# A change to a kernel

A Trainium2 kernel in raw Bass. Each change is traced through the code before it is run; then its result is given, and at the end why.

## The inputs

From the reference program:

~~~python
kernel_name = 'mk_sandwich_d1_jaxref_r4_3a0c24'
~~~

The reference program's inputs, by name, type and shape:

~~~text
L0_attn_x: float32 [16, 1024, 256]
L0_attn_Wq: float32 [256, 256]
L0_attn_Wk: float32 [256, 256]
L0_attn_Wv: float32 [256, 256]
L0_attn_Wo: float32 [256, 256]
L0_attn_lambda_q1: float32 [8]
L0_attn_lambda_k1: float32 [8]
L0_attn_lambda_q2: float32 [8]
L0_attn_lambda_k2: float32 [8]
L0_attn_subln_g: float32 [16]
L0_ffn_gate_w: float32 [32, 256]
L0_ffn_gate_b: float32 [32]
L0_ffn_w1: float32 [32, 257, 1024]
L0_ffn_w2: float32 [32, 1025, 256]
~~~

## The kernel

This version passes the check below. Parts that the changes do not touch are left out, as marked.

~~~python
import math
from contextlib import ExitStack
import numpy as np
import concourse.bass as bass
from concourse import mybir
F32 = mybir.dt.float32
BF16 = mybir.dt.bfloat16
ALU = mybir.AluOpType
ACT = mybir.ActivationFunctionType
AX = mybir.AxisListType
P = 128
S, D = 1024, 256
HEADS, HD = 16, 8
QKH = 2 * HEADS
VD = 2 * HD
EXPERTS, HIDDEN, TOPK = 32, 1024, 8
TILES = S // P
KC = D // P
HALF = S // 2
PARTS = 3
PAIR = 2
STACK_BUFS = 4
QUAD = 4
PRODUCTS = 6 * HD
SCORE_ROW, TRY_ROW = 0, 64
LAMBDA_INIT = 0.8 - 0.6 * math.exp(-0.3 * 12)
SCALE = HD ** -0.5
# ... lines 28 to 30 left out
def stack_loads(queue, q_scr, k_scr, first_head, q_stack, k_stack, loaded):
    heads_q = q_scr[bass.ds(first_head, QUAD)].rearrange("h r d s -> (r d) h s")
    heads_k = k_scr[bass.ds(first_head, QUAD)].rearrange("h r d s -> (r d) h s")
    for first_row in (SCORE_ROW, TRY_ROW):
        row = first_row
        for parts in (3, 2, 1):
            rows = parts * HD
            queue.dma_start(q_stack[row:row + rows].rearrange("r pair c s -> r (pair c) s"),
                            heads_q[0:rows]).then_inc(loaded, 16)
            row += rows
        row = first_row
# ... lines 42 to 47 left out
def hinted(nc, eng, first, end, slot=None):
    head = {} if slot is None else {eng.engine: slot}
    return nc.Fori(first, end, engines=(eng.engine,), hint_back_edge=True, head_slot=head)
class Build:
    def __init__(self, nc, io, batches, ctx):
        self.nc, self.io, self.B = nc, io, batches
        def shared(name, shape):
            return ctx.enter_context(nc.sbuf_tensor(name, shape, F32))
# ... lines 56 to 71 left out
    def project(self):
        nc, io, B = self.nc, self.io, self.B
        CHUNKS = 2 * KC
        RING = CHUNKS
        pairs = B // 2
        with ExitStack() as ctx:
            def sb(name, shape, dt=F32):
                return ctx.enter_context(nc.sbuf_tensor("pr_" + name, shape, dt))
            def sem(name):
                return ctx.enter_context(nc.semaphore("pr_" + name))
# ... lines 82 to 96 left out
            ps_t = ctx.enter_context(nc.psum_tensor("pr_ps_t", [P, 2, HALF], F32))
# ... lines 98 to 100 left out
            ones_set, stacks_loaded = sem("ones_set"), sem("stacks_loaded")
# ... lines 102 to 114 left out
            def batches(eng, slot, drain):
# ... lines 116 to 128 left out
            def _(sp):
# ... lines 130 to 137 left out
                for h in range(P // VD):
                    sp.dma_start(self.gain[h * VD:(h + 1) * VD], io["subln_g"].rearrange("(d o) -> d o", o=1)).then_inc(
# ... lines 140 to 147 left out
                sp.wait_ge(ones_set, 1)
                row = SCORE_ROW + PRODUCTS
                sp.dma_start(self.k_stack[row:row + PARTS].rearrange("r u pair c s -> r (u pair c) s"),
                             ones[:].unsqueeze(1).to_broadcast([PARTS, QUAD * STACK_BUFS, S])).then_inc(later_loaded, 16)
# ... lines 152 to 186 left out
            def _(pool):
# ... lines 188 to 190 left out
                nc.gpsimd.memset(ones[:], 1.0).then_inc(ones_set, 1)
                pool.wait_ge(pool_set, 3)
                pool.wait_ge(ones_set, 1)
                pool.sem_inc(part3_done, 2)
                def scale(m):
                    pool.wait_ge(var_done, m + 1)
                    nc.gpsimd.tensor_tensor(var[:], mean_var[:, :, 1], eps[:], ALU.add).then_inc(pool_step, 1)
# ... lines 198 to 202 left out
                    nc.gpsimd.tensor_tensor(shift[:], mean_var[:, :, 0], rstd[:], ALU.mult).then_inc(pool_step, 1)
                    pool.wait_ge(pool_step, 3 * m + 3)
                    nc.gpsimd.tensor_tensor(bias[:], zeros[:], shift[:], ALU.subtract).then_inc(rstd_done, 1)
                def add(c, ch):
                    pool.wait_ge(products_done, c + 2 - ch % 2 + 2)
                    out = rotated[:, ch // 2, ch % 2]
                    nc.gpsimd.tensor_tensor(out, out, from_odd[:, ch % 2], ALU.add if ch % 2 else ALU.subtract).then_inc(
# ... lines 210 to 214 left out
                def slot(n, i, u, ch, has, more, more2):
# ... lines 216 to 230 left out
                batches(pool, slot, drain)
            @block.scalar
            def _(act):
                act.sem_inc(t_copied, 2)
                act.sem_inc(v_copied, 2)
                for u in range(2):
                    act.sem_inc(v_stored[u], 16)
                for j in range(RING):
                    act.sem_inc(parts_stored[j], 16 * PARTS)
                def normalise(m, u):
# ... lines 241 to 243 left out
                    for t in range(TILES):
                        last = nc.scalar.activation(xn[:, t], x_in[:, u, t], ACT.Identity, bias=bias[:, t:t + 1],
                                                    scale=rstd[:, t:t + 1])
                    last.then_inc(xn_ready, 1)
                def copy_transposed(m, u, j):
# ... lines 249 to 251 left out
                    nc.scalar.copy(xn_t[:, u, j % KC, (j // KC) * HALF:(j // KC + 1) * HALF], ps_t[:, j % 2]).then_inc(
                        t_copied, 1)
                def first_part(c, n, ch):
                    act.wait_ge(add_done, c + 1 + 2)
                    act.wait_ge(parts_stored[ch], 16 * PARTS * (n + 1))
                    nc.scalar.copy(parts[:, ch, 0], rotated[:, ch // 2, ch % 2]).then_inc(part1_done, 1)
                def second_part(c, ch):
                    act.wait_ge(rest_done, c + 1 + 2)
                    nc.scalar.copy(parts[:, ch, 1], rest[:, ch % 2]).then_inc(part2_done, 1)
                def slot(n, i, u, ch, has, more, more2):
# ... lines 262 to 273 left out
                    nc.scalar.copy(v_view[:, 2 * ch:2 * ch + 2, :],
# ... lines 275 to 285 left out
                batches(act, slot, drain)
            @block.vector
            def _(dve):
                dve.sem_inc(products_done, 2)
                dve.sem_inc(add_done, 2)
                dve.sem_inc(rest_done, 2)
                def statistics(m, i, u):
                    dve.wait_ge(x_loaded[u], 16 * (i + 1))
                    if not (isinstance(m, int) and m == 0):
                        dve.wait_ge(var_done, m)
                    for t in range(TILES):
                        last = nc.vector.bn_stats(stats[:, t], x_in[:, u, t])
                    last.then_inc(dve_step, 1)
                    dve.wait_ge(dve_step, m + 1)
                    if not (isinstance(m, int) and m == 0):
                        dve.wait_ge(rstd_done, m)
                    dve.sem_inc(passed, 1)
                    for t in range(TILES):
                        last = nc.vector.bn_aggr(mean_var[:, t], stats[:, t])
                    last.then_inc(var_done, 1)
# ... lines 306 to 310 left out
                def slot(n, i, u, ch, has, more, more2):
# ... lines 312 to 315 left out
                    first, second = (from_odd[:, 0], from_odd[:, 1]) if ch % 2 else (rotated[:, ch // 2, 0],
# ... lines 317 to 319 left out
                    nc.vector.tensor_tensor(first, ps_q[:, ch % 2], (sin if ch % 2 else cos)[:], ALU.mult)
                    if ch % 2 == 0 and has(4):
                        dve.wait_ge(rest_done, c - 2 + 2)
                    nc.vector.tensor_tensor(second, ps_q[:, ch % 2], (cos if ch % 2 else sin)[:], ALU.mult).then_inc(
# ... lines 324 to 335 left out
                batches(dve, slot, drain)
            @block.tensor
            def _(pe):
                pe.sem_inc(v_done, 8)
                pe.wait_ge(const_loaded, 16 * CONSTS)
                def transposes(m, banks):
                    pe.wait_ge(xn_ready, m + 1)
                    for j in banks:
                        pe.wait_ge(t_copied, 4 * m + j - 1 + 2)
                        for t in range(4):
                            last = nc.tensor.transpose(ps_t[:, j % 2, t * P:(t + 1) * P],
                                                       xn[:, 4 * (j // KC) + t, (j % KC) * P:(j % KC + 1) * P], ident[:])
                        last.then_inc(t_done, 1)
                def slot(n, i, u, ch, has, more, more2):
# ... lines 350 to 354 left out
                    for half in range(2):
                        for k in range(KC):
                            last = nc.tensor.matmul(
                                ps_q[:, ch % 2, half * HALF:(half + 1) * HALF], w[:, k, ch // KC, cols],
                                xn_t[:, u, k, half * HALF:(half + 1) * HALF], start=(k == 0), stop=(k == KC - 1))
                    last.then_inc(q_done, 1)
                    if ch >= 2 and more:
                        transposes(n + 1, (0, 1) if ch == 2 else (2, 3))
                    pe.wait_ge(v_copied, c - 1 + 2)
                    for j in range(2):
                        t = 2 * ch + j
                        for k in range(KC):
                            last = nc.tensor.matmul(
                                ps_v[:, ch % 2, j * D:(j + 1) * D], xn_t[:, u, k, t * P:(t + 1) * P], w[:, k, 2, :],
                                start=(k == 0), stop=(k == KC - 1))
                    last.then_inc(v_done, 1)
                transposes(0, range(4))
                batches(pe, slot, lambda: None)
    def attend(self):
        nc, io, B = self.nc, self.io, self.B
        quads = B * QKH // QUAD
        BUFS = STACK_BUFS
        AHEAD = 1
        GROUPS = 2 * TILES
        LAG = 2
        HEAD = 8
        HALVES = 2 * 2 * GROUPS
        SLOTS = 3
        E_BUFS = 16
        E_GROUPS = E_BUFS // QUAD
        TRIES = QUAD * TILES
        SIDE = TRIES // 2
        BLK = 32
        BLOCKS = HALF // BLK
        loops = quads // BUFS - 1
        PE_HEAD, ACT_HEAD, DVE_HEAD = 200, 160, 176
        with ExitStack() as ctx:
            def sb(name, shape, dt=F32):
                return ctx.enter_context(nc.sbuf_tensor("at_" + name, shape, dt))
# ... lines 394 to 407 stand in the diff
            out = sb("out", [P, 2, HALF // 2])
            lam_in, lam_prod = sb("lam_in", [P, 4, HD]), sb("lam_prod", [P, 2, HD])
            lam_dot, lam_exp, neg_lam = sb("lam_dot", [P, 2]), sb("lam_exp", [P, 2]), sb("neg_lam", [P, 1])
            ps_e = ctx.enter_context(nc.psum_tensor("at_ps_e", [P, SLOTS, HALF], F32))
            ps_m = ctx.enter_context(nc.psum_tensor("at_ps_m", [P, 2, S], F32))
            ps_o = ctx.enter_context(nc.psum_tensor("at_ps_o", [P, HALF], F32))
            lam_loaded, lam_dots, lam_exps = sem("lam_loaded"), sem("lam_dots"), sem("lam_exps")
            lam_done, lam_step, ones_set, largest_set = sem("lam_done"), sem("lam_step"), sem("ones_set"), sem("largest_set")
            stacks_loaded = [sem(f"stacks_loaded{u}") for u in range(BUFS)]
            rows_loaded = [[sem(f"rows_loaded{c}{u}") for u in range(BUFS)] for c in range(2)]
            v_loaded = [sem(f"v_loaded{u}") for u in range(BUFS)]
            scores_done, exp_done, sums_done, sums_read = (sem("scores_done"), sem("exp_done"), sem("sums_done"),
                                                           sem("sums_read"))
            tries_done, max_done, max_turned, split_done = (sem("tries_done"), sem("max_done"), sem("max_turned"),
# ... lines 422 to 429 stand in the diff
                return {BUFS * HALVES - 2: 0, BUFS * HALVES - 1: 2}.get(at, at % SLOTS)
            def scores_since(u, j):
                return {0: 2, 1: 4, BUFS * HALVES - 2: 2, BUFS * HALVES - 1: 4}.get(HALVES * u + j, SLOTS)
            @block.sync
            def _(sp):
                for j, name in enumerate(("lambda_q1", "lambda_k1", "lambda_q2", "lambda_k2")):
                    sp.dma_start(lam_in[:, j], io[name].unsqueeze(0).to_broadcast([P, HD])).then_inc(lam_loaded, 16)
                def load_stacks(n, u):
                    stack_loads(sp, self.q_scr, self.k_scr, QUAD * n, q_stack[:, u], k_stack[:, u], stacks_loaded[u])
                def load_rows(n, u, c):
                    sp.wait_ge(split_done, 2 * n + c + 1)
                    maxima = self.max_scr[bass.ds(2 * n + c, 1)]
                    by_block = maxima.rearrange("o r pair (t g q) -> g (o pair t) r q", t=TILES, q=BLK)
                    for g in range(P // BLK):
                        sp.dma_start(by_block[g], parts[BLK * g:BLK * g + SIDE]).then_inc(max_stored, 16)
                    sp.wait_ge(max_stored, 16 * (P // BLK) * (2 * n + c + 1))
                    row = SCORE_ROW + PRODUCTS
# ... lines 447 to 454 stand in the diff
                        rows = self.attn_scr[bass.ds(2 * VD * n + VD * (g // 2), VD)]
                        columns = rows[:, (g % 2) * HALF:(g % 2 + 1) * HALF]
                        sp.dma_start(columns.rearrange("v (s c) -> s v c", s=2),
                                     out[32 * g:32 * g + 32, u % 2]).then_inc(out_stored[u % 2], 16)
                def turn(n, u, load, rows):
# ... lines 460 to 469 stand in the diff
                    load_v(u, u)
                    for c in range(2):
                        load_rows(u, u, c)
                with hinted(nc, sp, 0, loops) as i:
                    for u in range(BUFS):
                        turn(BUFS * i + u, u, True, True)
                for u in range(BUFS):
                    turn(BUFS * loops + u, u, False, u < BUFS - AHEAD)
                for u in range(2):
# ... lines 479 to 485 stand in the diff
                pool.wait_ge(ones_set, ONES)
                def split(h, base):
                    pool.wait_ge(max_turned, h + 1)
                    nc.gpsimd.tensor_tensor(negated[:], zeros[:], largest_t[:], ALU.subtract).then_inc(pool_step, 1)
                    if not (isinstance(h, int) and h == 0):
                        pool.wait_ge(max_stored, 16 * (P // BLK) * h)
                    nc.gpsimd.tensor_tensor(parts[:, 0], zeros[:], largest_t[:], ALU.subtract).then_inc(pool_step, 1)
                    pool.wait_ge(pool_step, base + 2)
                    nc.gpsimd.tensor_tensor(rest[:], negated[:], parts[:, 0], ALU.subtract).then_inc(pool_step, 1)
                    pool.wait_ge(pool_step, base + 3)
                    nc.gpsimd.tensor_tensor(parts[:, 1], rest[:], zeros[:], ALU.add).then_inc(pool_step, 1)
# ... lines 497 to 522 stand in the diff
                        nc.gpsimd.tensor_tensor(square[:, :, 0:width], square[:, :, 0:width], square[:, :, width:2 * width],
                                                ALU.add).then_inc(pool_step, 1)
                        step, width = step + 1, width // 2
                    pool.wait_ge(pool_step, base + step)
                    nc.gpsimd.tensor_tensor(mean_eps[:], square[:, :, 0], both[:], ALU.add).then_inc(pool_step, 1)
                    pool.wait_ge(pool_step, base + step + 1)
                    nc.gpsimd.tensor_tensor(rms[:], mean_eps[:], minus_half[:], ALU.pow).then_inc(pool_step, 1)
                    pool.wait_ge(pool_step, base + step + 2)
                    nc.gpsimd.tensor_tensor(attn_t[:].rearrange("p b s v -> p s b v"),
                                            attn[:].rearrange("p (s b) v -> p s b v", s=2),
                                            rms[:].rearrange("p (s b) -> p s b", s=2).unsqueeze(3).to_broadcast(
                                                [P, 2, BLOCKS // 2, VD]),
                                            ALU.mult).then_inc(attn_done, 1)
                def turn(n, rows, base):
                    if rows:
                        for c in range(2):
                            split(2 * (n + AHEAD) + c, base)
                            base = base + SPLIT_STEPS
                    finish(n, base)
                for h in range(2 * AHEAD):
                    split(h, SPLIT_STEPS * h)
                pool.wait_ge(lam_done, 1)
                start, steps = 2 * AHEAD * SPLIT_STEPS, 2 * SPLIT_STEPS + FINISH_STEPS
                with hinted(nc, pool, 0, loops) as i:
                    for u in range(BUFS):
                        turn(BUFS * i + u, True, start + steps * (BUFS * i + u))
                for u in range(BUFS):
                    n = BUFS * loops + u
                    turn(n, u < BUFS - AHEAD, start + steps * n - 2 * SPLIT_STEPS * max(0, u - (BUFS - AHEAD)))
            @block.scalar
            def _(act):
# ... lines 554 to 574 stand in the diff
                    dve.wait_ge(tries_done, TRIES * m + j + 1)
                    nc.vector.reduce_max(largest[:, u % 2, j // SIDE, j % SIDE:j % SIDE + 1], ps_m[:, j % 2], AX.X).then_inc(max_done, 1)
                def turn_maxima(m, u, c):
                    dve.wait_ge(max_done, TRIES * m + SIDE * (c + 1) + 2)
# ... lines 579 to 587 stand in the diff
                    nc.vector.transpose(out[:, u % 2], attn_t[:].rearrange("p b s v -> p (b s v)")).then_inc(out_done, 1)
                def period(n, u, g, tries, rows=True, last_quad=True, this_quad=True):
                    if tries:
                        maximum(n + AHEAD, u + AHEAD, 2 * g)
                    if g == 0 and rows:
# ... lines 593 to 604 stand in the diff
                    maximum(0, 0, j)
                    if j % SIDE == SIDE - 1:
                        turn_maxima(0, 0, j // SIDE)
                dve.wait_ge(lam_loaded, 64)
                for j in range(2):
                    last = nc.vector.tensor_tensor(lam_prod[:, j], lam_in[:, 2 * j], lam_in[:, 2 * j + 1], ALU.mult)
                last.then_inc(lam_step, 1)
                dve.wait_ge(lam_step, 1)
                nc.vector.reduce_sum(lam_dot[:], lam_prod[:], AX.X).then_inc(lam_dots, 1)
# ... lines 614 to 625 stand in the diff
                        turn(BUFS * i + u, u, True, True, True)
                for u in range(BUFS):
                    turn(BUFS * loops + u, u, u < BUFS - AHEAD, u + 1 < BUFS - AHEAD, u < BUFS - AHEAD)
            @block.tensor
            def _(pe):
                pe.sem_inc(sums_done, E_GROUPS)
                for u in range(BUFS):
                    pe.sem_inc(stacks_loaded[u], 16 * STACK_DMAS)
                def score(n, u, j):
                    c, kt, pair, half = j // 32, j // QUAD % TILES, j // 2 % 2, j % 2
                    rows = slice(SCORE_ROW, SCORE_ROW + PRODUCTS + PARTS)
                    pe.wait_ge(exp_done, HALVES * n + j + 1 - scores_since(u, j) + SLOTS)
                    nc.tensor.matmul(ps_e[:, bank(u, j)],
                                     k_stack[rows, u, pair, c, kt * P:(kt + 1) * P],
                                     q_stack[rows, u, pair, c, half * HALF:(half + 1) * HALF],
                                     start=True, stop=True, tile_position=(SCORE_ROW, 0)).then_inc(scores_done, 1)
                def weighted_sums(i, u, g, columns):
                    n = BUFS * i + u
                    c, kt = g // TILES, g % TILES
                    if g == 0:
                        pe.wait_ge(v_loaded[u], 16 * (i + 1))
                    if kt == 0:
# ... lines 648 to 656 stand in the diff
                        last.then_inc(sums_done, 1)
                def attempt(m, u, j, half):
                    c, pair, t = j // SIDE, j % SIDE // TILES, j % TILES
                    rows = slice(TRY_ROW, TRY_ROW + PRODUCTS)
                    if half == 0:
                        pe.wait_ge(max_done, TRIES * m + j + 1)
                    last = nc.tensor.matmul(ps_m[:, j % 2, half * HALF:(half + 1) * HALF],
                                            q_stack[rows, u, pair, c, t * P:(t + 1) * P],
                                            k_stack[rows, u, pair, c, half * HALF:(half + 1) * HALF],
                                            start=True, stop=True, tile_position=(TRY_ROW, 0))
                    if half == 1:
                        last.then_inc(tries_done, 1)
                def period(i, u, g, tries, last_quad=True, this_quad=True):
                    n = BUFS * i + u
                    i2, u2 = i + (u + AHEAD) // BUFS, (u + AHEAD) % BUFS
                    if g % TILES == 0 and this_quad:
                        pe.wait_ge(rows_loaded[g // TILES][u], 16 * (i + 1))
                    if g == 0 and tries:
                        pe.wait_ge(stacks_loaded[u2], 16 * STACK_DMAS * (i2 + 1))
                    for x in range(QUAD):
                        done = (g - LAG) % GROUPS
                        columns = {(0, False): slice(0, HALF // 2), (2, False): slice(HALF // 2, HALF),
                                   (2, True): slice(0, HALF)}.get((x, done % TILES == 0))
                        if columns is not None:
                            if g >= LAG and this_quad:
                                weighted_sums(i, u, done, columns)
                            elif g < LAG and last_quad:
                                weighted_sums(i - (u == 0), (u - 1) % BUFS, done, columns)
                        if this_quad:
                            score(n, u, QUAD * g + x)
                        if tries:
                            attempt(n + AHEAD, u2, 2 * g + x // 2, x % 2)
# ... lines 689 to 693 left out
                for g in range(HEAD):
                    period(0, 0, g, True, last_quad=False)
                def turn(i, u, tries, next_tries, next_quad):
                    for g in range(HEAD, GROUPS):
                        period(i, u, g, tries)
                    for g in range(HEAD if next_quad else LAG):
                        period(i + (u + 1) // BUFS, (u + 1) % BUFS, g, next_tries, this_quad=next_quad)
                with hinted(nc, pe, 0, loops, slot=PE_HEAD) as i:
                    for u in range(BUFS):
                        turn(i, u, True, True, True)
                for u in range(BUFS):
                    turn(loops, u, u < BUFS - AHEAD, u + 1 < BUFS - AHEAD, u + 1 < BUFS)
    def route(self):
# ... lines 707 to 713 left out
        TRANSPOSES, MERGES = 4, 3
        TURN_USES = TURN * TRANSPOSES + 2 * MERGES
        with ExitStack() as ctx:
            def sb(name, shape, dt=F32):
                return ctx.enter_context(nc.sbuf_tensor("ro_" + name, shape, dt))
            def sem(name):
                return ctx.enter_context(nc.semaphore("ro_" + name))
# ... lines 721 to 723 left out
            attn = sb("attn", [P, 2, KC, S])
# ... lines 725 to 740 left out
            ps_t = ctx.enter_context(nc.psum_tensor("ro_ps_t", [P, 2, HALF], F32))
# ... lines 742 to 755 left out
            def rounds(eng, one):
                for u in range(TURN):
                    one(0, u, True, u >= 1, u >= 2, False)
                if turns > 1:
                    with hinted(nc, eng, 1, turns) as i:
# ... lines 761 to 764 left out
            def uses_before(i, u):
                if isinstance(i, int) and i == 0:
                    return TRANSPOSES * max(0, u - 2)
                in_turn = TRANSPOSES * u + MERGES * (u // 2)
                if isinstance(i, int) and i == turns:
                    in_turn = (0, TRANSPOSES, 2 * TRANSPOSES + MERGES, 2 * TRANSPOSES + MERGES)[u]
                return TURN_USES * i - 2 * TRANSPOSES - 2 * MERGES + in_turn
            def bank(i, u, use):
                return (use + (0 if isinstance(i, int) and i == 0 else u // 2 * MERGES)) % 2
            @block.sync
            def _(sp):
                for u in range(2):
                    sp.dma_start(attn[:, u], self.attn_scr[u * D:(u + 1) * D].rearrange("(k p) s -> p k s", p=P)).then_inc(
                        attn_loaded[u], 16)
                    sp.dma_start(x_in[:, u], x[u]).then_inc(x_loaded[u], 16)
                def one(i, u, y, norm, turn, gate, more=True):
                    n = TURN * i + u
                    if y and more:
                        sp.wait_ge(y_done, BANKS * (n + 1))
                        sp.dma_start(attn[:, u % 2], self.attn_scr[bass.ds((n + 2) * D, D)].rearrange(
# ... lines 785 to 819 left out
            def _(pool):
# ... lines 821 to 825 left out
                for u in range(2):
                    pool.sem_inc(x1_stored[u], 16)
                def one(i, u, y, norm, turn, gate):
                    n = TURN * i + u
                    steps = 7 * n - 1 if norm else 0
                    def scale(side, links):
                        tiles = slice(side * SIDE, (side + 1) * SIDE)
                        pool.wait_ge(y_var_done, 2 * n + side + 1)
                        nc.gpsimd.tensor_tensor(y_var[:, tiles], y_mv[:, tiles, 1], eps[:, tiles], ALU.add).then_inc(pool_step, 1)
# ... lines 835 to 838 left out
                        nc.gpsimd.tensor_tensor(y_shift[:, tiles], y_mv[:, tiles, 0], y_rstd[:, tiles], ALU.mult).then_inc(
# ... lines 840 to 846 left out
                    if norm:
                        pool.wait_ge(x_var_done, n)
                        nc.gpsimd.tensor_tensor(x_var[:], x_mv[:, :, 1], eps[:], ALU.add).then_inc(pool_step, 1)
# ... lines 850 to 852 left out
                    if y:
                        scale(1, steps)
                        pool.wait_ge(x_loaded[u % 2], 16 * (2 * i + u // 2 + 1))
                        for side in range(2):
                            tiles = slice(side * SIDE, (side + 1) * SIDE)
                            pool.wait_ge(z_done, 2 * n + side + 1 + 2)
                            nc.gpsimd.tensor_tensor(x1[:, u % 2, tiles], x1[:, u % 2, tiles], x_in[:, u % 2, tiles],
                                                    ALU.add).then_inc(x1_done, 1)
                rounds(pool, one)
            @block.scalar
            def _(act):
                act.wait_ge(pool_set, 4)
                act.sem_inc(t_copied, 2)
                act.sem_inc(z_done, 2)
                def one(i, u, y, norm, turn, gate):
# ... lines 868 to 870 left out
                    end = TRANSPOSES if turn else 0
                    def norm_y(side):
                        act.wait_ge(y_rstd_done, 2 * n + side + 1)
                        for t in range(side * SIDE, (side + 1) * SIDE):
                            out = nc.scalar.activation(x1[:, u % 2, t], ps_y[:, t], ACT.Identity, bias=y_bias[:, t:t + 1],
                                                       scale=y_rstd[:, t:t + 1])
# ... lines 877 to 880 left out
                    if turn:
                        if not (isinstance(i, int) and i == 0):
                            act.wait_ge(logits_done, 2 * i - 1 + u // 2)
                        for j in range(TRANSPOSES):
                            act.wait_ge(t_done, use + j + 1)
                            nc.scalar.copy(xn_t[:, u % 2, j % KC, (j // KC) * HALF:(j // KC + 1) * HALF],
                                           ps_t[:, bank(i, u, j)]).then_inc(t_copied, 1)
                    if merge:
                        act.wait_ge(t_done, use + end + 1)
                        nc.scalar.copy(picked_t[:].rearrange("p t e -> p (t e)"), ps_t[:, bank(i, u, end)]).then_inc(t_copied, 1)
                    if y:
                        norm_y(1)
                    if merge:
                        act.wait_ge(t_done, use + end + 2)
                        nc.scalar.copy(merged[:], ps_t[0:ROWS, bank(i, u, end + 1), 0:D]).then_inc(t_copied, 1)
                        act.wait_ge(t_done, use + end + 3)
# ... lines 897 to 899 left out
                    if gate and u % 2 == 0:
                        act.wait_ge(max_done, q + 1)
                        nc.scalar.activation(weights[:], logits[:], ACT.Exp, bias=neg_max[:], accum_out=total[:]).then_inc(
# ... lines 903 to 905 left out
            def _(dve):
                nc.vector.tensor_scalar(wo[:].rearrange("p k n -> p (k n)"), wo_in[:].rearrange("p k n -> p (k n)"),
                                        gain[:], math.sqrt(VD) * (1.0 - LAMBDA_INIT), ALU.mult, ALU.mult).then_inc(wo_done, 1)
                for j in range(2):
                    dve.sem_inc(picked_stored[j], 16)
                def one(i, u, y, norm, turn, gate):
# ... lines 912 to 914 left out
                    def y_statistics(side):
                        for bank in range(side * BANKS // 2, (side + 1) * BANKS // 2):
                            dve.wait_ge(y_done, BANKS * n + bank + 1)
# ... lines 918 to 921 left out
                        dve.sem_inc(passed, 1)
# ... lines 923 to 927 left out
                    if gate and u % 2 == 1:
# ... lines 929 to 936 left out
                        nc.vector.scalar_tensor_tensor(out=picked[:, u // 2], in0=others[:], scalar=inv_total[:],
                                                       in1=weights[:], op0=ALU.mult, op1=ALU.mult).then_inc(picked_done, 1)
                    if norm:
# ... lines 940 to 945 left out
                        dve.sem_inc(passed, 1)
# ... lines 947 to 951 left out
                    if gate and u % 2 == 0:
                        dve.wait_ge(logits_done, q + 1)
                        nc.vector.tensor_scalar(logits[:], ps_l[0:ROWS], gate_b[:], None, ALU.add).then_inc(logits_read, 1)
                        dve.wait_ge(logits_read, q + 1)
                        dve.sem_inc(passed, 1)
                        nc.vector.max(out=top[:], in_=logits[:]).then_inc(gate_step, 1)
                        dve.wait_ge(gate_step, 4 * q + 1)
                        nc.vector.tensor_scalar(neg_max[:], top[:, 0:1], -1.0, None, ALU.mult).then_inc(max_done, 1)
# ... lines 960 to 969 left out
            def _(pe):
                pe.wait_ge(wo_done, 1)
                def one(i, u, y, norm, turn, gate):
# ... lines 973 to 975 left out
                    end = TRANSPOSES if turn else 0
                    ring = [ps_t[:, bank(i, u, k)] for k in range(TRANSPOSES + MERGES)]
                    def project(banks):
                        for bank in banks:
                            pe.wait_ge(z_done, 2 * n + bank // 2 + 1)
# ... lines 981 to 997 left out
                    if merge:
                        pe.wait_ge(picked_done, q + 1)
                        pe.wait_ge(t_copied, use + end + 1)
                        pe.sem_inc(pe_passed, 1)
# ... lines 1002 to 1017 left out
                    if merge:
                        pe.wait_ge(t_copied, use + end + 1 + 2)
# ... lines 1020 to 1026 left out
                    if merge:
                        pe.wait_ge(t_copied, use + end + 2 + 2)
                        pe.sem_inc(pe_passed, 1)
# ... lines 1030 to 1034 left out
    def experts(self):
# ... lines 1036 to 1039 left out
        with ExitStack() as ctx:
            def sb(name, shape, dt=F32):
                return ctx.enter_context(nc.sbuf_tensor("ex_" + name, shape, dt))
            def sem(name):
                return ctx.enter_context(nc.semaphore("ex_" + name))
# ... lines 1045 to 1051 left out
            ps_t = ctx.enter_context(nc.psum_tensor("ex_ps_t", [P, JC, P], F32))
            ps_o = ctx.enter_context(nc.psum_tensor("ex_ps_o", [P, HALF], F32))
# ... lines 1054 to 1087 left out
            def _(act):
                for u in range(2):
                    act.sem_inc(stored[u], 64)
# ... lines 1091 to 1104 left out
            def _(dve):
                dve.sem_inc(o_copied, 1)
                with hinted(nc, dve, 0, quads // 2) as i:
                    for u in range(2):
# ... lines 1109 to 1114 left out
                        nc.vector.tensor_copy(out[:, u], ps_o[:, 0:D]).then_inc(o_copied, 1)
            @block.tensor
            def _(pe):
# ... lines 1118 to 1122 left out
                with hinted(nc, pe, 0, quads // 2) as i:
                    for u in range(2):
# ... lines 1125 to 1127 left out
                        for half in range(2):
                            cols = slice(half * HALF, (half + 1) * HALF)
                            for k in range(KC + 1):
                                for j in range(4):
                                    out_j = ps_h[32 * j:32 * j + 32, cols]
                                    if k < KC:
                                        last = nc.tensor.matmul(out_j, tokens[:, u, k, j], w1[u][:, j, k, cols],
                                                                start=(k == 0), stop=False, tile_position=(0, 32 * j))
                                    else:
                                        last = nc.tensor.matmul(out_j, own[:, u, j], b1[:, cols], start=False, stop=True,
# ... lines 1138 to 1140 left out
                        for k in range(JC):
                            last = nc.tensor.transpose(ps_t[:, k], hidden[:, k * P:(k + 1) * P], ident[:])
# ... lines 1143 to 1146 left out
                        for k in range(JC + 1):
                            for j in range(4):
                                out_j = ps_o[32 * j:32 * j + 32, 0:D]
                                if k < JC:
                                    last = nc.tensor.matmul(out_j, hidden_t[:, k, 32 * j:32 * j + 32], w2[u][:, j, k],
                                                            start=(k == 0), stop=False, tile_position=(0, 32 * j))
                                else:
                                    last = nc.tensor.matmul(out_j, own[:, u, j], b2[:], start=False, stop=True,
                                                            tile_position=(0, 32 * j))
                        last.then_inc(o_done, 1)
    def scatter(self):
        nc, io, B = self.nc, self.io, self.B
        BUFS = 4
        RING = 4
        SIDE = TILES // 2
        with ExitStack() as ctx:
            def sb(name, shape, dt=F32):
                return ctx.enter_context(nc.sbuf_tensor("sc_" + name, shape, dt))
            def sem(name):
                return ctx.enter_context(nc.semaphore("sc_" + name))
# ... lines 1167 to 1173 left out
            ps = ctx.enter_context(nc.psum_tensor("sc_ps", [P, RING, SIDE, D], F32))
# ... lines 1175 to 1223 left out
            def _(pool):
# ... lines 1225 to 1231 left out
                def scale(m, k):
# ... lines 1233 to 1250 left out
            def _(act):
# ... lines 1252 to 1256 left out
                with hinted(nc, act, 0, turns) as i:
                    for k in range(UNITS):
# ... lines 1259 to 1262 left out
                        for t in range(SIDE):
                            last = nc.scalar.activation(out[:, u, t0 + t], ps[:, k % RING, t], ACT.Identity,
# ... lines 1265 to 1267 left out
            def _(dve):
                nc.vector.memset(expert_out[EXPERTS:P // 2], 0.0).then_inc(cleared[0], 1)
                nc.vector.memset(picked[EXPERTS:P // 2], 0.0).then_inc(cleared[0], 1)
                def statistics(m, k):
                    if not (isinstance(m, int) and m == 0):
                        dve.wait_ge(var_done, m)
                    for t in range(SIDE):
                        dve.wait_ge(y_done, SIDE * m + t + 2 - t % 2)
                        last = nc.vector.bn_stats(stats[:, t], ps[:, k % RING, t])
# ... lines 1277 to 1279 left out
                    for t in range(SIDE):
                        last = nc.vector.bn_aggr(mean_var[:, k % RING, t], stats[:, t])
# ... lines 1282 to 1349 left out
~~~

## The check

Each version is built for the chip and then run in the instruction-level simulator with its race detector on. The run must end, and the outputs must be finite and agree with the reference within bounds. A version can fail by a data race, a semaphore race, a deadlock, NaN or inf, wrong values, a read of memory that it has not written, or a refusal by the build. The simulator fills memory that was never written with NaN and refuses most reads of bytes that still belong to an earlier tile.

## Change 1, to the kernel above

~~~diff
--- before.py
+++ after.py
@@ -394,14 +394,15 @@
             def sem(name):
                 return ctx.enter_context(nc.semaphore("at_" + name))
             q_stack, k_stack = self.q_stack, self.k_stack
-            v = sb("v", [P, BUFS, 2, 2 * VD * TILES])
+            v = sb("v", [P, BUFS, 2, 3 * VD * TILES])
             e = sb("e", [P, E_BUFS, HALF])
             largest, largest_t = sb("largest", [P, 2, 2, BLK]), sb("largest_t", [P, BLK])
             zeros, negated, rest = sb("zeros", [P, BLK]), sb("negated", [P, BLK]), sb("rest", [P, BLK])
             parts = sb("parts", [P, PARTS, BLK], BF16)
-            sums_t = sb("sums_t", [P, 2, BLOCKS, BLK])
-            scaled_s1, both = sb("scaled_s1", [P, BLOCKS]), sb("both", [P, BLOCKS])
-            normed, attn_t = sb("normed", [P, 2, BLOCKS, VD]), sb("attn_t", [P, BLOCKS // 2, 2, VD])
+            sums, totals = sb("sums", [P, 2, HALF]), sb("totals", [P, 2, BLK])
+            crossed, crossed_t = sb("crossed", [P, HALF + BLK]), sb("crossed_t", [P, HALF + BLK])
+            second, both = sb("second", [P, BLOCKS, VD]), sb("both", [P, BLOCKS])
+            attn_t = sb("attn_t", [P, BLOCKS // 2, 2, VD])
             attn, square = sb("attn", [P, BLOCKS, VD]), sb("square", [P, BLOCKS, VD])
             mean_eps, rms = sb("mean_eps", [P, BLOCKS]), sb("rms", [P, BLOCKS])
             sixteen_eps, minus_half = sb("sixteen_eps", [P, BLOCKS]), sb("minus_half", [P, BLOCKS])
@@ -422,8 +423,12 @@
                                                             sem("split_done"))
             max_stored, attn_done, out_done = sem("max_stored"), sem("attn_done"), sem("out_done")
             out_stored, pool_step = [sem("out_stored0"), sem("out_stored1")], sem("pool_step")
-            ONES = 4
-            SPLIT_STEPS, FINISH_STEPS = 4, 14
+            ONES = 6
+            SPLIT_STEPS, FINISH_STEPS = 4, 11
+            DVE_HEAD_PERIODS, TURN_SUMS, TURN_OUT = 12, 5, 11
+            COPY_AT = QUAD * LAG - 1
+            TOTAL_DMAS = 2 * QUAD
+            crossed_done, totals_moved, sums_turned = sem("crossed_done"), sem("totals_moved"), sem("sums_turned")
             block = ctx.enter_context(nc.Block())
             def bank(u, j):
                 at = HALVES * u + j
@@ -447,8 +452,14 @@
                     sp.dma_start(q_stack[row:row + PARTS, u, :, c], maxima.rearrange("o r pair s -> (o r) pair s")).then_inc(
                         rows_loaded[c][u], 16)
                 def load_v(n, u):
-                    sp.dma_start(v[:, u, :, 0:VD * TILES],
+                    sp.dma_start(v[:, u, :, VD * TILES:2 * VD * TILES],
                                  self.v_scr[bass.ds(2 * n, 2)].rearrange("h p m -> p h m")).then_inc(v_loaded[u], 16)
+                def move_totals(n, c):
+                    sp.wait_ge(sums_read, 2 * n + c + 1 + 1)
+                    sp.wait_ge(crossed_done, 2 * n + 2)
+                    for g in range(QUAD):
+                        row = 32 * g + (0 if c else VD)
+                        sp.dma_start(totals[32 * g:32 * g + BLOCKS, c], sums[row:row + 1, c]).then_inc(totals_moved, 16)
                 def store(n, u):
                     sp.wait_ge(out_done, n + 1)
                     for g in range(QUAD):
@@ -460,10 +471,13 @@
                     if rows:
                         load_rows(n + AHEAD, (u + AHEAD) % BUFS, 0)
                         load_v(n + AHEAD, (u + AHEAD) % BUFS)
+                    move_totals(n, 0)
+                    if rows:
                         load_rows(n + AHEAD, (u + AHEAD) % BUFS, 1)
                     if load:
                         sp.wait_ge(scores_done, HALVES * (n + 1))
                         load_stacks(n + BUFS, u)
+                    move_totals(n, 1)
                     store(n, u)
                 sp.wait_ge(ones_set, ONES)
                 for u in range(AHEAD):
@@ -479,7 +493,10 @@
                     sp.wait_ge(out_stored[u], 16 * QUAD * (1 + quads // 2))
             @block.gpsimd
             def _(pool):
-                nc.gpsimd.memset(v[:, :, :, VD * TILES:], 1.0).then_inc(ones_set, 1)
+                nc.gpsimd.memset(v[:, :, :, 0:VD * TILES], 1.0).then_inc(ones_set, 1)
+                nc.gpsimd.memset(v[:, :, :, 2 * VD * TILES:], 1.0).then_inc(ones_set, 1)
+                nc.gpsimd.memset(totals[:], 1.0).then_inc(ones_set, 1)
+                pool.sem_inc(crossed_done, 2)
                 nc.gpsimd.memset(zeros[:], 0.0).then_inc(ones_set, 1)
                 nc.gpsimd.memset(sixteen_eps[:], VD * EPS).then_inc(ones_set, 1)
                 nc.gpsimd.memset(minus_half[:], -0.5).then_inc(ones_set, 1)
@@ -497,26 +514,25 @@
                     pool.wait_ge(pool_step, base + 4)
                     nc.gpsimd.tensor_tensor(parts[:, 2], rest[:], parts[:, 1], ALU.subtract).then_inc(split_done, 1)
                 def finish(n, base):
-                    s1, s2 = sums_t[:, 0, :, VD], sums_t[:, 1, :, VD]
                     pool.wait_ge(sums_read, 2 * n + 2 + 1)
-                    nc.gpsimd.tensor_tensor(scaled_s1[:], s1, neg_lam[:].to_broadcast([P, BLOCKS]), ALU.mult).then_inc(
-                        pool_step, 1)
-                    nc.gpsimd.tensor_tensor(both[:], s1, s2, ALU.mult).then_inc(pool_step, 1)
-                    nc.gpsimd.tensor_tensor(normed[:, 0], sums_t[:, 0, :, 0:VD], s2.unsqueeze(2).to_broadcast([P, BLOCKS, VD]),
-                                            ALU.mult).then_inc(pool_step, 1)
+                    if not (isinstance(n, int) and n == 0):
+                        pool.wait_ge(sums_turned, n)
+                    nc.gpsimd.tensor_tensor(crossed[:, 0:HALF], sums[:, 0], sums[:, 1], ALU.mult).then_inc(crossed_done, 1)
+                    pool.wait_ge(totals_moved, 16 * TOTAL_DMAS * (n + 1))
+                    nc.gpsimd.tensor_tensor(crossed[:, HALF:], totals[:, 0], totals[:, 1], ALU.mult).then_inc(crossed_done, 1)
+                    pool.wait_ge(sums_turned, n + 1)
+                    by_block = crossed_t[:, 0:HALF].rearrange("p (b v) -> p b v", v=2 * VD)
+                    s1_s2 = crossed_t[:, HALF:HALF + BLOCKS]
+                    nc.gpsimd.tensor_tensor(second[:], by_block[:, :, VD:],
+                                            neg_lam[:].unsqueeze(2).to_broadcast([P, BLOCKS, VD]), ALU.mult).then_inc(pool_step, 1)
+                    nc.gpsimd.tensor_tensor(both[:], s1_s2, s1_s2, ALU.mult).then_inc(pool_step, 1)
                     pool.wait_ge(pool_step, base + 1)
-                    nc.gpsimd.tensor_tensor(normed[:, 1], sums_t[:, 1, :, 0:VD],
-                                            scaled_s1[:].unsqueeze(2).to_broadcast([P, BLOCKS, VD]),
-                                            ALU.mult).then_inc(pool_step, 1)
+                    nc.gpsimd.tensor_tensor(attn[:], by_block[:, :, 0:VD], second[:], ALU.add).then_inc(pool_step, 1)
                     pool.wait_ge(pool_step, base + 2)
-                    nc.gpsimd.tensor_tensor(both[:], both[:], both[:], ALU.mult).then_inc(pool_step, 1)
-                    pool.wait_ge(pool_step, base + 4)
-                    nc.gpsimd.tensor_tensor(attn[:], normed[:, 0], normed[:, 1], ALU.add).then_inc(pool_step, 1)
-                    pool.wait_ge(pool_step, base + 5)
                     nc.gpsimd.tensor_tensor(both[:], both[:], sixteen_eps[:], ALU.mult).then_inc(pool_step, 1)
-                    pool.wait_ge(pool_step, base + 6)
+                    pool.wait_ge(pool_step, base + 3)
                     nc.gpsimd.tensor_tensor(square[:], attn[:], attn[:], ALU.mult).then_inc(pool_step, 1)
-                    step = 8
+                    step = 5
                     width = VD // 2
                     while width:
                         pool.wait_ge(pool_step, base + step)
@@ -554,21 +570,36 @@
                 act.wait_ge(lam_dots, 1)
                 nc.scalar.activation(lam_exp[:], lam_dot[:], ACT.Exp).then_inc(lam_exps, 1)
                 act.sem_inc(exp_done, SLOTS)
-                with hinted(nc, act, 0, loops + 1, slot=ACT_HEAD) as i:
+                act.sem_inc(sums_read, 1)
+                def exponentials(n, u, first, end):
+                    for j in range(first, end):
+                        act.wait_ge(scores_done, HALVES * n + j + 1)
+                        if j % QUAD == 0:
+                            act.wait_ge(sums_done, GROUPS * n + j // QUAD + 1 - E_GROUPS + E_GROUPS)
+                        nc.scalar.activation(e[:, j % E_BUFS], ps_e[:, bank(u, j)], ACT.Exp,
+                                             scale=SCALE).then_inc(exp_done, 1)
+                def copy_sums(n, c):
+                    act.wait_ge(sums_done, GROUPS * n + TILES * (c + 1) + E_GROUPS)
+                    act.wait_ge(crossed_done, 2 * n + 2)
+                    nc.scalar.copy(sums[:, c], ps_o[:]).then_inc(sums_read, 1)
+                def turn(n, u, last):
+                    exponentials(n, u, COPY_AT, HALVES // 2 + COPY_AT)
+                    copy_sums(n, 0)
+                    exponentials(n, u, HALVES // 2 + COPY_AT, HALVES)
+                    if not last:
+                        exponentials(n + 1, (u + 1) % BUFS, 0, COPY_AT)
+                    copy_sums(n, 1)
+                exponentials(0, 0, 0, COPY_AT)
+                with hinted(nc, act, 0, loops, slot=ACT_HEAD) as i:
                     for u in range(BUFS):
-                        n = BUFS * i + u
-                        for j in range(HALVES):
-                            act.wait_ge(scores_done, HALVES * n + j + 1)
-                            if j % QUAD == 0:
-                                act.wait_ge(sums_done, GROUPS * n + j // QUAD + 1 - E_GROUPS + E_GROUPS)
-                            nc.scalar.activation(e[:, j % E_BUFS], ps_e[:, bank(u, j)], ACT.Exp,
-                                                 scale=SCALE).then_inc(exp_done, 1)
+                        turn(BUFS * i + u, u, False)
+                for u in range(BUFS):
+                    turn(BUFS * loops + u, u, u == BUFS - 1)
             @block.vector
             def _(dve):
                 nc.vector.memset(largest[:], 0.0).then_inc(largest_set, 1)
                 dve.wait_ge(largest_set, 1)
                 dve.sem_inc(max_done, 2)
-                dve.sem_inc(sums_read, 1)
                 for u in range(2):
                     dve.sem_inc(out_stored[u], 16 * QUAD)
                 def maximum(m, u, j):
@@ -579,9 +610,9 @@
                     if not (isinstance(m, int) and m == 0 and c == 0):
                         dve.wait_ge(split_done, 2 * m + c)
                     nc.vector.transpose(largest_t[:], largest[:, u % 2, c]).then_inc(max_turned, 1)
-                def turn_sums(n, c):
-                    dve.wait_ge(sums_done, GROUPS * n + TILES * (c + 1) + E_GROUPS)
-                    nc.vector.transpose(sums_t[:, c].rearrange("p b d -> p (b d)"), ps_o[:]).then_inc(sums_read, 1)
+                def turn_sums(n):
+                    dve.wait_ge(crossed_done, 2 * (n + 1) + 2)
+                    nc.vector.transpose(crossed_t[:], crossed[:]).then_inc(sums_turned, 1)
                 def turn_out(n, u):
                     dve.wait_ge(attn_done, n + 1)
                     dve.wait_ge(out_stored[u % 2], 16 * QUAD * ((n + 2 - u % 2) // 2))
@@ -593,12 +624,10 @@
                         turn_maxima(n, u, 1)
                     if g == TILES and rows:
                         turn_maxima(n + 1, u + 1, 0)
-                    if g == LAG - 1 and last_quad:
-                        turn_sums(n - 1, 1)
-                    if g == HEAD - 1 and last_quad:
+                    if g == TURN_SUMS and last_quad:
+                        turn_sums(n - 1)
+                    if g == TURN_OUT and last_quad:
                         turn_out(n - 1, u - 1)
-                    if g == TILES + LAG - 1 and this_quad:
-                        turn_sums(n, 0)
                     if tries:
                         maximum(n + AHEAD, u + AHEAD, 2 * g + 1)
                 for j in range(TRIES):
@@ -614,12 +643,12 @@
                 dve.wait_ge(lam_exps, 1)
                 nc.vector.tensor_scalar(neg_lam[:], lam_exp[:, 1:2], lam_exp[:, 0:1], -LAMBDA_INIT, ALU.subtract,
                                         ALU.add).then_inc(lam_done, 1)
-                for g in range(HEAD):
+                for g in range(DVE_HEAD_PERIODS):
                     period(0, 0, g, True, rows=False, last_quad=False)
                 def turn(n, u, tries, next_tries, rows):
-                    for g in range(HEAD, GROUPS):
+                    for g in range(DVE_HEAD_PERIODS, GROUPS):
                         period(n, u, g, tries, rows)
-                    for g in range(HEAD):
+                    for g in range(DVE_HEAD_PERIODS):
                         period(n + 1, u + 1, g, next_tries, rows)
                 with hinted(nc, dve, 0, loops, slot=DVE_HEAD) as i:
                     for u in range(BUFS):
@@ -648,9 +677,11 @@
                         pe.wait_ge(sums_read, 2 * n + c + 1)
                     if columns.start == 0:
                         pe.wait_ge(exp_done, HALVES * n + QUAD * (g + 1) + SLOTS)
+                    first = (0 if c else VD * TILES) + kt
                     for tile in range(QUAD):
                         last = nc.tensor.matmul(
-                            ps_o[32 * tile:32 * tile + 32, columns], v[:, u, tile // 2, kt::TILES],
+                            ps_o[32 * tile:32 * tile + 32, columns],
+                            v[:, u, tile // 2, first:first + 2 * VD * TILES - kt:TILES],
                             e[:, (QUAD * g + tile) % E_BUFS, columns],
                             start=(kt == 0), stop=(kt == TILES - 1 and columns.stop == HALF), tile_position=(0, 32 * tile))
                     if columns.stop == HALF:
~~~

### Trace

1. Hunks in order.
- `v` grows to `3 * VD * TILES`. `sums_t`, `scaled_s1` and `normed` go. `sums`, `totals`, `crossed`, `crossed_t` and `second` arrive.
- `ONES` becomes 6 and `FINISH_STEPS` 11. `DVE_HEAD_PERIODS` 12, `TURN_SUMS` 5, `TURN_OUT` 11 and `COPY_AT` 7 are new, as are three semaphores.
- SP: `load_v` moves to columns 128:256, and `move_totals` is added twice per turn.
- Pool: three memsets, `crossed_done` preset to 2, and `finish` rewritten.
- ACT: takes over reading `ps_o` (`copy_sums`) and the `sums_read` preset; the exponentials are split at 7 and 39.
- DVE: `turn_sums(n)` turns `crossed`. It is called at g = 5, `turn_out` at g = 11, and the head is 12 periods.
- PE: new stationary slice of `v`.

2. Stationary slice. With c = 0, kt = 3: first = 131, stop = 131 + 256 - 3 = 384, step 8, which gives 32 columns: 16 of v, then 16 ones. With c = 1, kt = 3: 3 to 256, 16 ones then 16 of v. Columns 0:128 and 256:384 are memset and 128:256 is loaded. Each `ps_o` strip holds o1 above s1 for c = 0, and s2 above o2 for c = 1. The product is o1·s2 above s1·o2, and `by_block[:, :, 0:VD]` plus `neg_lam` times the rest is the old algebra.

3. Totals. `row = 32 * g + (0 if c else VD)` takes s1 from row 16 and s2 from row 0, both ones rows. 512 elements go to 16 partitions of 32. Source shape [1, 512] against destination [16, 32]: element counts agree. The DMA page tells of copies whose two sides split their dims differently, while the builder's own shape check is not visible. The other rows of `totals` hold 1.0 from the memset, so `crossed[:, HALF:]` is written on all 128 partitions. Turned, columns 512:528 hold s1·s2 by block. `ONES`: two v memsets, totals, zeros, sixteen_eps and minus_half make 6.

4. Pool steps: second 1, both 2, attn 3, both·eps 4, square 5, four halvings 6 to 9, mean_eps 10, rms 11. `step = 5` and `FINISH_STEPS` 11 agree. The wait `base + 2` covers both, and `base + 3` covers attn.

5. Can ACT overwrite `sums` early? `copy_sums(n, c)` waits `crossed_done >= 2n + 2`. The second increment of quad n-1 comes after `pool.wait_ge(totals_moved, 16 * TOTAL_DMAS * n)` in that quad, so both the Pool reader and the eight DMAs are finished. `crossed` is guarded by `sums_turned >= n`. `crossed_t` of n-1 was read before the Pool wait on `base + 9`, ahead of crossed n. No overlap there.

6. Is `attn_t` still protected, now that `sums_read` no longer comes from DVE? Pool waits `sums_turned >= n + 1`. DVE issues `turn_sums(n)` at g = 5 of quad n+1, after `turn_out(n - 1)` at g = 11 of quad n. The PSUM page gives the VectorE queue as strict FIFO, so that order replaces the lost one.

7. ACT against PE. HALVES = 64. Group 15 of quad n finishes at g = 1, x = 2 of quad n+1, just before score 6. ACT runs exponentials 0 to 6 and then copies. PE first needs the copy at g = 2, x = 2, before score 10. For c = 0, group 7 finishes before score 38, and ACT copies after exponential 38. No cycle between these two.

8. The DVE head. Before, `for g in range(HEAD)` ran g = 0..7 with `rows=False`. Now g = 0..11 runs with `rows=False`. What does `rows` gate? In `period`: `if g == 0 and rows` does the transpose `turn_maxima(n, u, 1)`, and `if g == TILES and rows: turn_maxima(n + 1, u + 1, 0)`. TILES is 8, so the second gate now falls inside the head. For n = 0, g = 8 it is false, and `turn_maxima(1, 1, 0)` is not issued there.

Is it issued elsewhere? The first `turn(0, 0, ...)` runs g = 12..15 of quad 0, which meet neither gate, then g = 0..11 of quad 1. Its g = 0 gives `turn_maxima(1, 1, 1)` and its g = 8 gives `turn_maxima(2, 2, 0)`. So the maxima of quad 1, c = 0 are never turned.

9. Counts. The initial loop over TRIES calls `turn_maxima(0, 0, 0)` and `(0, 0, 1)`, so `max_turned` = 2. Pool runs `split(0)` and `split(1)` in its prologue, so `split_done` = 2. Pool then enters `turn(0)`, and its first act is `split(2)`, which executes `pool.wait_ge(max_turned, 3)`.

DVE reaches period n = 1, g = 0. `turn_maxima(1, 1, 1)` executes `dve.wait_ge(split_done, 2 * m + c)` with m = 1, c = 1, that is 3, before its transpose can increment `max_turned`. The third `split_done` increment is that of `split(2)`. Pool waits for DVE's third turn, and DVE waits for Pool's third split.

10. Could something else lift either count? The printed increment of `max_turned` is the transpose in `turn_maxima`, and of `split_done` the last op of `split`. Neither is preset in the printed Pool and DVE preambles. The lines of `period` at both gates stand as context in the diff. Nothing breaks the pair.

The rest follows. SP blocks in `load_rows(1, 1, 0)` on `split_done >= 3`. `rows_loaded[0][1]` stays empty, and PE stops at its wait for quad 1, g = 0. DVE may stop even before `turn_maxima(1, 1, 1)` if PE's tries run dry, with the same outcome.

11. The tail shows the same slip. The final call with u = 2 has `rows` true and runs g = 8 of the last quad. It asks for `turn_maxima` of a quad past the end, whose `max_done` count needs tries that are not made. The remaining place is space: `v` adds 4 KiB and the new buffers several more. Some shared allocations are left out, so the full total cannot be formed.

12. Weighing: the new arithmetic, buffer guards and Pool counts hold. The lengthened head drops one transpose of the maxima, which leaves a circular wait between Pool and DVE on every schedule, before any quad's output is finished. A build refusal of the reshaping DMA or a shortage of space are the smaller alternatives that would come first. The forecast is a deadlock in `attend` at the passage from quad 0 to quad 1.

Verdict before the run: it deadlocks (chance of passing: 3 in 100).

### Result

The version deadlocked.

~~~text
DeadlockException: Deadlock detected!
simulate(): machine quiescent with 7 timeline(s) still parked — deadlock:
  Core 0: PE waits for SP, SP waits for PL, PL waits for DVE, DVE waits for PE.
  The program has branches, so an instruction said to be still to come may never run.
  Core 0: PE is stuck at I-6535 (RegisterAlu, just before kernel.py:682): at_rows_loaded01 (Sem142) is 0 and must be >= 16. SP I-1858 (DMACopy, kernel.py:452) would add 16, but comes 9 instructions after I-13357, where SP is stuck; 1 more instruction would add to it.
  Core 0: SP is stuck at I-13357 (FusedRegOps, just before kernel.py:449): at_split_done (Sem160) is 2 and must be >= 3. PL I-2566 (TensorTensor, kernel.py:515) would add 1, but comes 8 instructions after I-2548, where PL is stuck; 13 more instructions would add to it.
  Core 0: PL is stuck at I-2548 (TensorTensor, kernel.py:506): at_max_turned (Sem159) is 2 and must be >= 3. DVE I-5210 (StreamTranspose, kernel.py:612) would add 1, but comes 3 instructions after I-5201, where DVE is stuck; 13 more instructions would add to it.
  Core 0: DVE is stuck at I-5201 (TensorReduce, kernel.py:607): at_tries_done (Sem157) is 64 and must be >= 65. PE I-6269 (Matmult, kernel.py:694) adds 1 on each pass of its loop, and PE is stuck in that loop at I-6535; 207 more instructions would add to it.
  Core 0: ACT is stuck at I-13438 (FusedRegOps, just before kernel.py:579): at_scores_done (Sem153) is 64 and must be >= 65. PE I-6256 (Matmult, kernel.py:667) adds 1 on each pass of its loop, and PE is stuck in that loop at I-6535; 479 more i
~~~

## Trying a fix

Step 8 found it: `turn_maxima(1, 1, 0)` is lost, so `at_max_turned` stays 2 below 3 and `at_split_done` 2 below 3. DVE's 65 is `TRIES * 2 + 0 + 1`. Gating `g == TILES` on `tries` restores it and also cures step 11's extra call.

~~~diff
--- before.py
+++ after.py
@@ -623,5 +623,5 @@
                     if g == 0 and rows:
                         turn_maxima(n, u, 1)
-                    if g == TILES and rows:
+                    if g == TILES and tries:
                         turn_maxima(n + 1, u + 1, 0)
                     if g == TURN_SUMS and last_quad:
~~~

Quad 0 now turns the first half of quad 1 at g = 8, after maximum 16 gives a count of 51 against 50. In the tail, `next_tries` allows the turns for the last two quads and none beyond; the gate at g = 0 keeps `rows`. No count or space changes. The risk is a fault hidden so far in the crossed sums, chiefly the DMA from 512 columns to 16 by 32; the traced guards and counts make that the smaller likelihood. Chance of passing: 84 in 100.

The patched version passed the check.

The passing run confirms that every wait is now met and the values agree; the patched version was not run on a chip. The patch cures the omission, keeps the whole change and adds no wait beyond those inside the restored `turn_maxima` call, which the kernel before the change also made. In the tail it also drops the call past the last quad, which no run tested alone. The forecast's "a count of 51 against 50" holds: 32 + 17 maxima and the preset 2.

## Why change 1 failed

The rule comes from the code: each wait needs its increment, and a period that moves from the loop body into the head takes the head's flags with it. In the kernel before the change the head ended at HEAD = 8, so g = 8 of quad 0 ran in the first `turn` with `rows` true, and of the two gates on `rows` only the one at g = 0 fell under `rows=False`. The counts are plain semaphore waits, so a chip would hang too.

The trace in hindsight. The forecast was right. Step 8 decided it, by finding that g = 8 now falls in the `rows=False` head.

Step 9 is false where it says "DVE waits for Pool's third split". `maximum(2, 2, 0)` comes first in that period and holds DVE at `tries_done` 65 with 64 reached. Step 10 put this as only possible ("may stop"), yet PE's `rows_loaded` wait precedes every attempt for quad 2, so it is certain. Step 12's "a circular wait between Pool and DVE" is false for the same reason: the circle that closes runs from PE to SP to Pool to DVE and back to PE. The cause is unaffected.

Step 11's second slip holds by the code: with u = 2 in the tail, `rows` is true and `next_tries` false. The patched version lacks it, since `tries` is false there. The build doubts of step 12 are settled: the build accepted the space and the reshaping DMA, and the patched version's values agree with the reference.

To carry over. When the point where a software-pipelined loop is split moves, list every `g ==` gate that crosses it and check the flags passed to head and tail, counting the waits and increments of each side.
